# A change to a kernel

A Trainium2 kernel in raw Bass. Each change is traced through the code before it is run; then its result is given, and at the end why.

## The inputs

From the reference program:

~~~python
kernel_name = 'mk_rec_standalone_d1_rec_r8_9c35a6'
_drawn_inputs = setup_inputs
def setup_inputs(seed: int=0):
    np.random.seed(seed)
    _w = jnp.asarray
    def _rec_inputs():
        import jax
        import jax.numpy as jnp
        _rk = jax.random.key(seed)
        r_goods = -6.35064e-05 + 0.99983 * jax.random.normal(jax.random.fold_in(_rk, 1), (2048, 200, 32), jnp.float32)
        r_candidate_ad = -0.00499425 + 1.0058 * jax.random.normal(jax.random.fold_in(_rk, 2), (2048, 32), jnp.float32)
        return (r_goods, r_candidate_ad)
    r_goods, r_candidate_ad = _rec_inputs()
    def _L0_rec_setup():
        import jax, jax.numpy as jnp
        import numpy as np
        B, N, K = (1024, 200, 32)
        HID = 36
        IN_DIM = K * (K + 2)
        key = jax.random.key(seed)
        ks = jax.random.split(key, 4)
        candidate_ad = jax.random.normal(ks[0], (B, K), dtype=jnp.float32)
        goods = jax.random.normal(ks[1], (B, N, K), dtype=jnp.float32)
        W1 = jax.random.normal(ks[2], (IN_DIM, HID), dtype=jnp.float32) * (1.0 / np.sqrt(IN_DIM))
        b1 = jnp.zeros((HID,), dtype=jnp.float32)
        W2 = jax.random.normal(ks[3], (HID, 1), dtype=jnp.float32) * (1.0 / np.sqrt(HID))
        b2 = jnp.zeros((1,), dtype=jnp.float32)
        return {'candidate_ad': candidate_ad, 'goods': goods, 'W1': W1, 'b1': b1, 'W2': W2, 'b2': b2}
    _L0_rec_all = _L0_rec_setup()
    _L0_rec_in = {k: v for k, v in _L0_rec_all.items() if k in ('W1', 'b1', 'W2', 'b2')}
    del _L0_rec_all
    return {'r_goods': r_goods, 'r_candidate_ad': r_candidate_ad, 'L0_rec_W1': _L0_rec_in['W1'], 'L0_rec_b1': _L0_rec_in['b1'], 'L0_rec_W2': _L0_rec_in['W2'], 'L0_rec_b2': _L0_rec_in['b2']}
def setup_inputs(seed=0):
    import zlib
    import numpy as np
    out = dict(_drawn_inputs(seed))
    spreads = {'L0_rec_b1': (0.0, 0.352)}
    factors = {}
    for name, (base, spread) in spreads.items():
        noise = np.random.default_rng([zlib.crc32(name.encode()), seed]).standard_normal(out[name].shape)
        drawn = base * np.exp(spread * noise) if base else spread * noise
        out[name] = jnp.asarray(drawn.astype(out[name].dtype))
    for name, factor in factors.items():
        out[name] = (out[name] * factor).astype(out[name].dtype)
    return out
~~~

## The kernel

This version passes the check below.

~~~python
from contextlib import ExitStack
import concourse.bass as bass
from concourse import mybir
F32 = mybir.dt.float32
BF16 = mybir.dt.bfloat16
ALU = mybir.AluOpType
ACT = mybir.ActivationFunctionType
P = 128
B, N, K, H = 2048, 200, 32, 36
Q = 4
HALF_H = H // 2
ROWS = 3 * H + HALF_H
DUO_B = 7
U = 4
DUOS = 294
UNITS = 2 * DUOS
TILES = UNITS // U
BLOCK = 4
COL_TILES = 4
DUOS_C = BLOCK * U // 2 // COL_TILES
SLOTS = 16
TURNS = TILES // SLOTS
REST = TILES - TURNS * SLOTS
TURN_BLOCKS = SLOTS // BLOCK
BLOCKS = TURNS * TURN_BLOCKS
ACT_SLOTS = 8
BD_SLOTS = 4
SUM_LAG = 2
LAG = 9
PARTS = 3
CUT_AT = BLOCK + 2
MOVE_AT = 12
WIDE = 1
WIDE_SLOTS = 2 * BLOCK
LOAD = 1
STORE = 8
W1_CHUNKS = 6
BANK = 512
C_QMASK = 0
C_B1 = C_QMASK + Q
C_B2 = C_B1 + 2
C_W1B = C_B2 + 1
C_W1A = C_W1B + H
C_W2 = C_W1A + 2 * P
C_ALL = C_W2 + DUOS_C * 2 * 32
def build(nc, goods_t, cand_t, w1_outer, small, spread, out_t):
    with ExitStack() as ctx:
        def sb(name, shape, dt=F32):
            return ctx.enter_context(nc.sbuf_tensor(name, shape, dt))
        def ps(name, shape):
            return ctx.enter_context(nc.psum_tensor(name, shape, F32))
        def sem(name):
            return ctx.enter_context(nc.semaphore(name))
        goods = sb("goods", [P, SLOTS, U, N])
        act = sb("act", [P, ACT_SLOTS, U, N])
        wb = sb("wb", [P, H, DUOS, 2])
        bd = sb("bd", [P, BD_SLOTS, U, ROWS])
        consts = sb("consts", [P, C_ALL])
        spread_sb = sb("spread_sb", [PARTS * 32, DUOS_C * 2, P], BF16)
        bias = sb("bias", [P, DUOS, 2])
        wsum = sb("wsum", [P, TURN_BLOCKS, N])
        wide = sb("wide", [P, WIDE_SLOTS, WIDE, N])
        left = sb("left", [P, N])
        parts = sb("parts", [P, 2, PARTS, N], BF16)
        stack = sb("stack", [PARTS * 32, 2, COL_TILES, N], BF16)
        out_stage = sb("out_stage", [P, SLOTS * U])
        act_flat = act[:, :, :, :].rearrange("p t u n -> p (t u n)")
        w1_bd = act_flat[:, 0:H * P].rearrange("p (h c) -> p h c", h=H)
        cand = act_flat[:, H * P:H * P + UNITS].rearrange("p (a d) -> p a d", a=2)
        qmask = consts[:, C_QMASK:C_QMASK + Q]
        b1 = consts[:, C_B1:C_B1 + 2]
        b2 = consts[:, C_B2:C_B2 + 1]
        w1_goods = consts[:, C_W1B:C_W1B + H]
        w1_cand = consts[:, C_W1A:C_W1A + 2 * P].rearrange("p (a c) -> p a c", a=2)
        w2 = consts[:, C_W2:C_ALL].rearrange("p (v c) -> p v c", c=32)
        bias_flat = bias[:, :, :].rearrange("p d a -> p (d a)")
        z_ps = [[ps(f"z_ps{a}{b}", [P, BANK]) for b in range(2)] for a in range(2)]
        w_ps = [ps(f"w_ps{a}", [P, BANK]) for a in range(2)]
        spread_ps = [ps(f"spread_ps{a}", [P, BANK]) for a in range(2)]
        wb_ps = [z_ps[0][0], z_ps[0][1], z_ps[1][0], z_ps[1][1]]
        consts_loaded = sem("consts_loaded")
        cand_loaded = sem("cand_loaded")
        spread_loaded = sem("spread_loaded")
        w1_loaded = [sem(f"w1_loaded{i}") for i in range(W1_CHUNKS)]
        goods_loaded = [sem(f"goods_loaded{i}") for i in range(SLOTS // LOAD)]
        stack_loaded = [[sem(f"stack_loaded{i}{m}") for m in range(COL_TILES)] for i in range(2)]
        wide_loaded = [sem(f"wide_loaded{i}") for i in range(WIDE_SLOTS)]
        out_stored = [sem(f"out_stored{i}") for i in range(SLOTS // STORE)]
        wb_made = sem("wb_made")
        wb_kept = [sem("wb_kept0"), sem("wb_kept1")]
        bias_made = sem("bias_made")
        bias_kept = sem("bias_kept")
        bd_ready = sem("bd_ready")
        z_done = sem("z_done")
        act_done = sem("act_done")
        w_made = sem("w_made")
        w_kept = sem("w_kept")
        part_step = sem("part_step")
        spread_done = sem("spread_done")
        pooled = sem("pooled")
        block = ctx.enter_context(nc.Block())
        def turns(eng, step):
            for u in range(SLOTS):
                step(0, u)
            with eng.Fori(1, TURNS) as turn:
                for u in range(SLOTS):
                    step(turn, u)
        def reached(turn, u, least):
            return not isinstance(turn, int) or SLOTS * turn + u >= least
        def moved(turn, b):
            return 16 * (TURN_BLOCKS // 2 * turn + b // 2 + 1)
        def by_dma(turn, v):
            return 0 if isinstance(turn, int) and SLOTS * turn + v >= SLOTS * TURNS - BLOCK else WIDE
        @block.sync
        def _(sp):
            sp.dma_start(cand, cand_t[:, :, :]).then_inc(cand_loaded, 16)
            step_h = H // W1_CHUNKS
            for c in range(W1_CHUNKS):
                sp.dma_start(w1_bd[:, c * step_h:(c + 1) * step_h, :],
                             w1_outer[:, c * step_h:(c + 1) * step_h, :]).then_inc(w1_loaded[c], 16)
            def move(turn, b):
                sp.wait_ge(part_step, 3 * (TURN_BLOCKS * turn + b) + 3)
                for m in range(COL_TILES):
                    sp.dma_start(stack[:, b % 2, m, :],
                                 parts[32 * m:32 * m + 32, b % 2, :, :]).then_inc(stack_loaded[b % 2][m], 16)
            def widen(b, v, units):
                slot = BLOCK * (b % 2) + v
                for w in range(units):
                    row = 32 * (v % 2 * 2 + w) + DUO_B * (v // 2)
                    sp.dma_start(wide[:, slot, w, :],
                                 wsum[row:row + Q, b % TURN_BLOCKS, :].unsqueeze(1).broadcast_to([Q, K, N])
                                 ).then_inc(wide_loaded[slot], 16)
            def moves(turn, u):
                if reached(turn, u, MOVE_AT):
                    b, v = (u - MOVE_AT) // BLOCK, (u - MOVE_AT) % BLOCK
                    if v == 0:
                        move(turn, b)
                    widen(b, v, by_dma(turn, BLOCK * b + v))
            def store(turn, offset, tiles):
                tile = SLOTS * turn + offset
                sp.wait_ge(pooled, 2 * (tile + tiles))
                sp.dma_start(out_t[:, bass.ds(U * tile, U * tiles)],
                             out_stage[:, U * offset:U * (offset + tiles)]).then_inc(out_stored[offset // STORE], 16)
            def step(turn, u):
                moves(turn, u)
                if u % STORE == STORE - 1 and reached(turn, u, SLOTS):
                    store(turn - 1, u + 1 - STORE, STORE)
                if u % LOAD == 0:
                    load(turn, u, LOAD)
            def load(turn, u, tiles):
                tile = SLOTS * turn + u
                if reached(turn, u, SLOTS):
                    sp.wait_ge(pooled, 2 * (tile - SLOTS + tiles))
                sp.dma_start(goods[:, u:u + tiles, :, :].rearrange("p t s n -> p (t s n)"),
                             goods_t[:, bass.ds(tile, tiles), :].rearrange("p t n -> p (t n)")
                             ).then_inc(goods_loaded[u // LOAD], 16)
            turns(sp, step)
            for u in range(MOVE_AT + 1):
                if u < REST and u % LOAD == 0:
                    load(TURNS, u, min(LOAD, REST - u))
                moves(TURNS, u)
            store(TURNS - 1, 0, STORE)
            store(TURNS - 1, STORE, STORE)
            store(TURNS, 0, REST)
            sp.wait_ge(out_stored[0], 16 * (TURNS + 1))
            sp.wait_ge(out_stored[1], 16 * TURNS)
        @block.gpsimd
        def _(pool):
            pool.wait_ge(consts_loaded, 16)
            pool.wait_ge(wb_kept[0], H)
            pool.wait_ge(wb_kept[1], H)
            def step(turn, u):
                slot = u % BD_SLOTS
                tile = SLOTS * turn + u
                if reached(turn, u, BD_SLOTS):
                    pool.wait_ge(z_done, 2 * (tile - BD_SLOTS) + 2)
                src = wb[:, :, bass.ds(U // 2 * tile, U // 2), :].rearrange("p h d a -> p (d a) h")
                nc.gpsimd.tensor_tensor(
                    bd[:, slot, :, 0:3 * H].rearrange("p u (q h) -> p u q h", q=3),
                    src.unsqueeze(2).broadcast_to([P, U, 3, H]),
                    qmask[:, 0:3].unsqueeze(1).unsqueeze(3).broadcast_to([P, U, 3, H]), ALU.mult).then_inc(bd_ready, 1)
                for a in range(2):
                    src = wb[:, HALF_H * a:HALF_H * (a + 1), bass.ds(U // 2 * tile, U // 2), a]
                    nc.gpsimd.tensor_tensor(
                        bd[:, slot, a::2, 3 * H:ROWS], src.rearrange("p h d -> p d h"),
                        qmask[:, 3:4].unsqueeze(1).broadcast_to([P, U // 2, HALF_H]), ALU.mult).then_inc(bd_ready, 1)
            turns(pool, step)
            for u in range(REST):
                step(TURNS, u)
        @block.tensor
        def _(pe):
            pe.wait_ge(cand_loaded, 16)
            for h in range(H):
                if h % (H // W1_CHUNKS) == 0:
                    pe.wait_ge(w1_loaded[h // (H // W1_CHUNKS)], 16)
                for a in range(2):
                    if h >= 2:
                        pe.wait_ge(wb_kept[a], h - 1)
                    nc.tensor.matmul(wb_ps[2 * (h % 2) + a][:, 0:DUOS], w1_bd[:, h, :], cand[:, a, :],
                                     start=True, stop=True).then_inc(wb_made, 1)
            pe.wait_ge(consts_loaded, 16)
            for a in range(2):
                nc.tensor.matmul(spread_ps[a][:, 0:DUOS], w1_cand[:, a, :], cand[:, a, :],
                                 start=True, stop=True).then_inc(bias_made, 1)
            pe.wait_ge(spread_loaded, 16)
            pe.wait_ge(bias_kept, 2)
            def row_sums(turn, v, a, tiles=2):
                tile = SLOTS * turn + v
                k = TURN_BLOCKS * turn + v // BLOCK
                if a == 0:
                    pe.wait_ge(act_done, 2 * (tile + tiles))
                    if v % BLOCK == 0 and (not isinstance(k, int) or k >= 2):
                        pe.wait_ge(w_kept, 2 * (k - 1))
                d = v % BLOCK // 2
                short = isinstance(tile, int) and tile + 2 > TILES
                for m in range(U // 2 * tiles):
                    last = nc.tensor.matmul(w_ps[v // BLOCK % 2][32 * m:32 * m + 32, 0:N], w2[0:ROWS, 2 * d + a, :],
                                            act[0:ROWS, (v + m // 2) % ACT_SLOTS, m % 2 * 2 + a, :],
                                            start=(d == 0 and a == 0),
                                            stop=(a == 1 and (d == DUOS_C - 1 or isinstance(tile, int)
                                                              and tile + 2 * tiles > TILES)),
                                            skip_group_check=True)
                last.then_inc(w_made, 1)
            def spread_half(turn, v, half):
                tile = SLOTS * turn + v
                m, d = v % 2 * 2 + half, v % BLOCK // 2
                if v % BLOCK < 2:
                    pe.wait_ge(stack_loaded[v // BLOCK % 2][m], moved(turn, v // BLOCK))
                if not isinstance(tile, int) or tile >= 1:
                    pe.wait_ge(pooled, 2 * (tile - 1) + half + 1)
                for a in range(1 if half < by_dma(turn, v) else 0, 2):
                    last = nc.tensor.matmul(spread_ps[half][:, N * a:N * a + N], spread_sb[:, 2 * d + a, :],
                                            stack[:, (v // BLOCK) % 2, m, :], start=True, stop=True)
                last.then_inc(spread_done, 1)
            def products(turn, u, half):
                tile = SLOTS * turn + u
                if half == 0:
                    if u % LOAD == 0:
                        pe.wait_ge(goods_loaded[u // LOAD], 16 * (turn + 1))
                    pe.wait_ge(bd_ready, 3 * tile + 3)
                if reached(turn, u, 2):
                    pe.wait_ge(act_done, 2 * (tile - 2) + half + 1)
                for a in range(2):
                    last = nc.tensor.matmul(z_ps[u % 2][half][0:ROWS, N * a:N * a + N],
                                            bd[:, u % BD_SLOTS, 2 * half + a, :], goods[:, u, 2 * half + a, :],
                                            start=True, stop=True)
                last.then_inc(z_done, 1)
            def step(turn, u):
                for half in range(2):
                    if reached(turn, u, LAG):
                        spread_half(turn, u - LAG, half)
                    products(turn, u, half)
                if reached(turn, u, SUM_LAG):
                    row_sums(turn, u - 2 - u % 2, u % 2)
            turns(pe, step)
            for u in range(REST):
                step(TURNS, u)
            row_sums(TURNS, 0, 1)
            for a in range(2):
                row_sums(TURNS, 2, a, tiles=1)
            for u in range(REST, LAG + REST):
                for half in range(2):
                    spread_half(TURNS, u - LAG, half)
        @block.scalar
        def _(sc):
            sc.dma_start(consts[:, :], small[:, :]).then_inc(consts_loaded, 16)
            sc.dma_start(spread_sb[:, :, :], spread[:, :, :]).then_inc(spread_loaded, 16)
            sc.wait_ge(consts_loaded, 16)
            for h in range(H):
                sc.wait_ge(wb_made, 2 * h + 2)
                nc.scalar.activation(wb[:, h, :, 1], wb_ps[2 * (h % 2) + 1][:, 0:DUOS], ACT.Identity,
                                     bias=w1_goods[:, h:h + 1]).then_inc(wb_kept[1], 1)
            sc.wait_ge(bias_kept, 2)
            def keep(turn, b, made=BLOCK):
                sc.wait_ge(w_made, BLOCK * (TURN_BLOCKS * turn + b) + made)
                if not isinstance(turn, int) or TURN_BLOCKS * turn + b >= 2:
                    for m in range(COL_TILES):
                        sc.wait_ge(stack_loaded[b % 2][m], moved(turn, b - 2))
                for kept in (wsum[:, b % TURN_BLOCKS, :], parts[:, b % 2, 0, :]):
                    nc.scalar.activation(kept, w_ps[b % 2][:, 0:N], ACT.Identity, bias=b2).then_inc(w_kept, 1)
            def step(turn, u):
                tile = SLOTS * turn + u
                if u % 4 == 0 and reached(turn, u, ACT_SLOTS):
                    sc.wait_ge(w_made, tile + 4 - ACT_SLOTS)
                for half in range(2):
                    sc.wait_ge(z_done, 2 * tile + half + 1)
                    for a in range(2):
                        last = nc.scalar.activation(act[0:ROWS, u % ACT_SLOTS, 2 * half + a, :],
                                                    z_ps[u % 2][half][0:ROWS, N * a:N * a + N], ACT.Sigmoid,
                                                    bias=bias_flat[0:ROWS, bass.ds(U * tile + 2 * half + a, 1)])
                    last.then_inc(act_done, 1)
                first = u + 1 - CUT_AT
                if first % BLOCK == 0 and reached(turn, u, CUT_AT - 1):
                    keep(turn, first // BLOCK)
            turns(sc, step)
            for u in range(REST):
                step(TURNS, u)
            keep(TURNS, 0, REST + 1)
        @block.vector
        def _(dve):
            dve.wait_ge(consts_loaded, 16)
            for h in range(H):
                dve.wait_ge(wb_made, 2 * h + 1)
                nc.vector.tensor_scalar(wb[:, h, :, 0], wb_ps[2 * (h % 2)][:, 0:DUOS], w1_goods[:, h:h + 1], None,
                                        ALU.add).then_inc(wb_kept[0], 1)
            for a in range(2):
                dve.wait_ge(bias_made, a + 1)
                nc.vector.tensor_scalar(bias[:, :, a], spread_ps[a][:, 0:DUOS], b1[:, a:a + 1], None,
                                        ALU.add).then_inc(bias_kept, 1)
            def cut(turn, b):
                k, half = TURN_BLOCKS * turn + b, b % 2
                dve.wait_ge(w_kept, 2 * k + 2)
                nc.vector.tensor_tensor(left[:, :], wsum[:, b % TURN_BLOCKS, :], parts[:, half, 0, :], ALU.subtract).then_inc(part_step, 1)
                dve.wait_ge(part_step, 3 * k + 1)
                nc.vector.tensor_copy(parts[:, half, 1, :], left[:, :]).then_inc(part_step, 1)
                dve.wait_ge(part_step, 3 * k + 2)
                nc.vector.tensor_tensor(parts[:, half, 2, :], left[:, :], parts[:, half, 1, :],
                                        ALU.subtract).then_inc(part_step, 1)
            def visits(turn, v):
                return SLOTS // WIDE_SLOTS * turn + v // WIDE_SLOTS
            def pool_tile(turn, v):
                tile = SLOTS * turn + v
                if v % STORE == 0 and (not isinstance(tile, int) or tile >= SLOTS):
                    dve.wait_ge(out_stored[v // STORE % 2], 16 * (turn + v // SLOTS))
                for half in range(2):
                    if half < by_dma(turn, v):
                        dve.wait_ge(wide_loaded[v % WIDE_SLOTS], 16 * (WIDE * visits(turn, v) + half + 1))
                    dve.wait_ge(spread_done, 2 * tile + half + 1)
                    for a in range(2):
                        unit = 2 * half + a
                        column = v % SLOTS * U + unit
                        if half < by_dma(turn, v) and a == 0:
                            sums = wide[:, v % WIDE_SLOTS, half, :]
                        else:
                            sums = spread_ps[half][:, N * a:N * a + N]
                        last = nc.vector.tensor_tensor_reduce(
                            goods[:, v % SLOTS, unit, :], sums, goods[:, v % SLOTS, unit, :],
                            1.0, 0.0, ALU.mult, ALU.add, out_stage[:, column:column + 1])
                    last.then_inc(pooled, 1)
            def step(turn, u):
                if reached(turn, u, LAG):
                    pool_tile(turn, u - LAG)
                first = u - CUT_AT
                if first % BLOCK == 0 and reached(turn, u, CUT_AT):
                    cut(turn, first // BLOCK)
            turns(dve, step)
            for u in range(LAG + REST):
                pool_tile(TURNS, u - LAG)
                if u == CUT_AT - BLOCK:
                    cut(TURNS, -1)
                if u == REST + 1:
                    cut(TURNS, 0)
def kernel(r_goods, r_candidate_ad, L0_rec_W1, L0_rec_b1, L0_rec_W2, L0_rec_b2):
    import numpy as np
    import concourse.bacc as bacc
    from concourse.bass_utils import run_bass_kernel_spmd
    f32 = np.float32
    w1 = np.asarray(L0_rec_W1)
    b1 = np.asarray(L0_rec_b1)
    w2 = np.asarray(L0_rec_W2)[:, 0]
    w1_cand, w1_goods, w1_out = w1[:K], w1[K:2 * K], w1[2 * K:].reshape(K, K, H)
    batch_of = np.array([[DUO_B * d + (q if a == 0 else 4 + q if q < 3 else 3) for q in range(Q)]
                         for d in range(DUOS) for a in range(2)])
    goods = np.zeros((DUO_B * DUOS, N, K), f32)
    goods[:B] = np.asarray(r_goods)
    cands = np.zeros((DUO_B * DUOS, K), f32)
    cands[:B] = np.asarray(r_candidate_ad)
    goods_t = np.ascontiguousarray(goods[batch_of].transpose(1, 3, 0, 2)).reshape(P, TILES, U * N)
    cand_t = np.ascontiguousarray(
        cands[batch_of].reshape(DUOS, 2, Q, K).transpose(2, 3, 1, 0)).reshape(P, 2, DUOS)
    w1_outer = np.zeros((Q, K, H, Q, K), f32)
    w1a = np.zeros((Q, K, 2, P), f32)
    b1c = np.zeros((P, 2), f32)
    w2c = np.zeros((P, DUOS_C, 2, 32), f32)
    qmask = np.zeros((Q, K, Q), f32)
    spread = np.zeros((32, PARTS, DUOS_C, 2, Q, K), mybir.dt.np(BF16))
    for q in range(Q):
        w1_outer[q, :, :, q, :] = w1_out.transpose(0, 2, 1)
        qmask[q, :, q] = 1.0
        for a in range(2):
            hs = slice(0, H) if q < 3 else slice(HALF_H * a, HALF_H * (a + 1))
            rows = slice(H * q, H * q + H) if q < 3 else slice(3 * H, ROWS)
            w1a[q, :, a, rows] = w1_cand[:, hs]
            b1c[rows, a] = b1[hs]
            for d in range(DUOS_C):
                batch = DUO_B * d + batch_of[a, q]
                w2c[rows, d, a, batch] = w2[hs]
                spread[batch, :, d, a, q, :] = 1.0
    small = np.zeros((P, C_ALL), f32)
    small[:, C_QMASK:C_B1] = qmask.reshape(P, Q)
    small[:, C_B1:C_B2] = b1c
    small[:, C_B2] = np.asarray(L0_rec_b2)[0]
    small[:, C_W1B:C_W1A] = np.tile(w1_goods, (Q, 1))
    small[:, C_W1A:C_W2] = w1a.reshape(P, 2 * P)
    small[:, C_W2:C_ALL] = w2c.reshape(P, DUOS_C * 2 * 32)
    nc = bacc.Bacc("TRN2", target_bir_lowering=False, num_devices=1)
    arrays, args = {}, []
    for name, a in (("goods_t", goods_t), ("cand_t", cand_t), ("w1_outer", w1_outer.reshape(P, H, P)),
                    ("small", small), ("spread", spread.reshape(PARTS * 32, DUOS_C * 2, P))):
        arrays[name] = a
        args.append(nc.dram_tensor(name, a.shape, mybir.dt.from_np(a.dtype), kind="ExternalInput").ap())
    out_t = nc.dram_tensor("out_t", (P, UNITS), F32, kind="ExternalOutput").ap()
    build(nc, *args, out_t)
    r = run_bass_kernel_spmd(nc, [arrays], core_ids=[0])
    got = np.asarray(r.results[0]["out_t"]).reshape(Q, K, DUOS, 2).transpose(2, 3, 0, 1)
    batches = np.concatenate((got[:, 0], got[:, 1, 0:3]), axis=1)
    return np.ascontiguousarray(batches.reshape(DUO_B * DUOS, K)[:B])
~~~

## The check

Each version is built for the chip and then run in the instruction-level simulator with its race detector on. The run must end, and the outputs must be finite and agree with the reference within bounds. A version can fail by a data race, a semaphore race, a deadlock, NaN or inf, wrong values, a read of memory that it has not written, or a refusal by the build. The simulator fills memory that was never written with NaN and refuses most reads of bytes that still belong to an earlier tile. The race detector takes semaphore waits and drains, with what follows from them, as order. Queue order serves between TensorE's matmuls and transposes, except in the row-tile case below; on another engine it does not order a compute instruction's write after an earlier compute instruction's read, whatever the distance. It also counts as data races, when nothing orders them, two engines on one PSUM bank and 32-partition quadrant, reads included; two matmuls from different row tiles of one tiling mode into one bank and quadrant; and two Pool instructions in which different Q7 cores both read or both write the same 16 partitions, the cores being counted from each operand's start partition. A wait on an engine's compute instruction covers its earlier compute instructions. Most reads of SBUF or PSUM bytes last written under another tensor's name are refused, padding included.

## Change 1, to the kernel above

~~~diff
--- before.py
+++ after.py
@@ -26,10 +26,10 @@
 ACT_SLOTS = 8
 BD_SLOTS = 4
 SUM_LAG = 2
-LAG = 9
+LAG = 10
 PARTS = 3
 CUT_AT = BLOCK + 2
-MOVE_AT = 12
+MOVE_AT = 11
 WIDE = 1
 WIDE_SLOTS = 2 * BLOCK
 LOAD = 1
~~~

### Trace

1. The diff. Hunk line one: `LAG` 9 to 10. It shifts `spread_half(turn, u - LAG, half)` on TensorE and `pool_tile(turn, u - LAG)` on VectorE, with both tails (`range(REST, LAG + REST)`, `range(LAG + REST)`). Buffers: `stack`, `wide`, `goods`, `out_stage`, the two `spread_ps` banks; semaphores `pooled`, `spread_done`, `stack_loaded`, `wide_loaded`, `out_stored`. Line two: `MOVE_AT` 12 to 11. It shifts `move` and `widen` on the SP queue. Shapes and space do not change.

2. Constants: UNITS 588, TILES 147, TURNS 9, REST 3. Tile coverage with LAG 10: turn 0 handles tiles 0..5 at u=10..15; turn t, u=0 handles 16t-10. TensorE's remainder steps handle 134..136, its tail (u=3..12) 137..146. VectorE's tail (u=0..12) handles 134..146. No tile is lost or repeated.

3. SP coverage with MOVE_AT 11: turn 0, u=11..14 gives b=0, v=0..3; u=15 gives b=1, v=0. Turn 1, u=0 gives (-11)//4=-3, v=1, which is block 1 continued. Tail u=0..11 gives tiles 133..144, ending with b=0, v=0, block 36. `by_dma` switches at tile 140 on all three sides; the dynamic turns reach at most tile 133. Counts agree.

4. Does the new offset deadlock? `move` of block b is at SP step 4b+11; loads before it need `pooled` through tile 4b-6, VectorE step 4b+4. Its `part_step` wait needs cut b, VectorE step 4b+6, after `pool_tile` of 4b-4. That tile needs move b-1, SP step 4b+7, earlier on the queue. Each chain steps back, so no cycle. `out_stored`: v=-8 at u=2 waits 16(t-1), and v=0 at u=10 waits 16t; in the turns the stores are at SP steps 16t-1 and 16t+7, with loads before them needing only tiles pooled long before, and in the tail the `store` that tile 144 waits for comes after move 36, whose cut at u=4 precedes tile 144. Closed.

5. Is `wide` overwritten early? Widen T is at SP step T+11, after load T+10, which waits for tiles through T-6; the slot's former reader is T-8. Tail: the last load, tile 146, covers tiles through 130, but widen 139 needs 131. `move` of block 34, tail u=3, waits `part_step` 105; cut 34 is at step 142, after `pool_tile` 132. That covers 131.

6. Is `wsum` overwritten early? `keep` of b waits `w_made` through PE step 4b+5, where `spread_half` of tile 4b-5 has waited for pooled tile 4b-6. The former slot's widened tiles end at 4b-13. At block 36 the row sums follow the wait of tile 136. Closed.

7. Is `stack` overwritten early? Move b writes `stack[:, b % 2, m, :]`, last read by the matmuls of block b-2, ending at tile 4b-5. In the steady loop cut b follows `pool_tile` of 4b-4, which waited `spread_done` for 4b-4, and so for 4b-5 too. Closed for b through 35: in the tail, cut 35 is at u=2 after tile 136, and 4·35-5=135.

8. Block 36 is cut by a literal place instead: `if u == REST + 1: cut(TURNS, 0)`, u=4, step 148 rather than 150. With LAG 10 the tile pooled before it is 144+4-10=138. The requirement is 4·36-5=139. With LAG 9 it was exactly 139, so the margin was zero and is now short by one tile.

9. Which bytes? Tile 139 is v=-5: v//4=-2, so stack half 0; v%2=1, so m=2 and 3. Its `spread_half` matmuls read `stack[:, 0, 2, :]` and `stack[:, 0, 3, :]`. Move 36 has b=0 and writes `stack[:, 0, m, :]` for m=0..3. Same bytes, a read and a later DMA write.

10. Does another wait close it? SP before move 36 (tail u=11): `part_step` 108 for move 35, then `part_step` 111. No load follows u=2, widening ends with tile 139, and `store` waits come after the moves. Cut 36 waits `w_kept` from `keep(TURNS, 0, REST + 1)`, which depends on row sums issued before the tail spreads. `pool_tile` 138 waits `spread_done` 278; tile 139's halves raise it to 279 and 280. Nothing SP has observed includes them. The Trainium skill's DMA page, Rules for kernel authors, gives completion semaphores as the ordering for dependent DMAs; none here covers these matmul reads.

11. Semaphore side: `stack_loaded[0][2..3]` is waited on at tile 137, pooled before cut 36, so no semaphore race arises there. `out_stage` stores still wait on `pooled`.

12. Finding: the tail move of block 36 can overwrite the stack parts that tile 139's matmuls read, with no chain between them. Values may still come out right by timing, but the race detector judges the missing order. The forecast is a data race on `stack`, first met in the tail.

Verdict before the run: it fails with a data race (chance of passing: 4 in 100).

### Result

The version failed with a data race.

~~~text
RaceCondition: Single-core race (core 0)
WRITE(stack) without proper synchronization with prior op READ(stack) which is PE instruction #1668, but this WRITE is only synchronized with PE instructions through #1667. The current op is SDMA packets on HWDGE queue of SP (qSPDynamicHW) engines 0,1,2,3,4,5,6,7,8,9,10,11,12,13,14,15 (#456 on engine 0).
Prior Instruction I-1921 :  PE Matmult wait:S[pooled]>=277 out=[dt.float32@spread_ps0_set+200:[[512, 128], [1, 200]]] in=[dt.bfloat16@stack_set+400:[[1600, 96], [1, 200]], dt.bfloat16@spread_sb_set+384:[[512, 96], [1, 128]]] start_tensor_calc=True stop_tensor_calc=True tile_size=(128, 128) tile_position=(0, 0)  update:S[spread_done]++1
Current Instruction I-397 :  SP DMACopy out=[dt.bfloat16@stack_set+400:[[1600, 96], [1, 1], [1, 200]]] in=[dt.bfloat16@parts_set+76800:[[1200, 32], [200, 3], [1, 200]]] queue=qSPDynamicHW mode=Copy oob_is_err=True cce_op=AluOpType.bypass single_packet=False ant_dge_precooked=False  update:S[stack_loaded02]+=16
~~~

## Trying a fix

Steps 8 to 10 found it. The prior Matmult waits pooled>=277 = 2·138+1, so it is tile 139, half 0; stack+400 is m = 2 of half 0, which the DMACopy for stack_loaded02 overwrites. `cut(TURNS, 0)` must follow `pool_tile` of 139, so its literal place has to follow `LAG`.

~~~diff
--- before.py
+++ after.py
@@ -349,5 +349,5 @@
                 if u == CUT_AT - BLOCK:
                     cut(TURNS, -1)
-                if u == REST + 1:
+                if u == LAG - BLOCK - 1:
                     cut(TURNS, 0)
 def kernel(r_goods, r_candidate_ad, L0_rec_W1, L0_rec_b1, L0_rec_W2, L0_rec_b2):
~~~

The new place is u = 5, after `pool_tile` of 139 has waited spread_done 280; move 36 waits part_step 111 and so follows both halves of tile 139. Tiles through 143 need only blocks 34 and 35, whose cuts come at or before u = 2, so the delay closes no cycle. Block 36 is first needed at tile 144. The other tail reuses hold by the recount; an unseen race on another buffer is the remaining risk. Chance of passing: 93 in 100.

The patched version passed the check.

The run confirms that the order is complete with `LAG = 10` and `MOVE_AT = 11` kept; the patched version was not run on a chip. The patch cures the fault and gives up only the block 36 cut's place ahead of tile 139's pooling. `if u == CUT_AT - BLOCK:` stays literal, with one tile of margin. The forecast's "Tiles through 143 need only blocks 34 and 35" is wrong: tail tiles 134 and 135 belong to block 33. That block's cut comes earlier still, so the delay still closes no cycle.

## Why change 1 failed

The deciding rule is the check's: only semaphore waits and drains, with what follows from them, order a DMA write after a PE read. Before the change, `pool_tile` of 139 and its wait for `spread_done` 280 preceded the block 36 cut.

A chip lacks the ordering too, but tile 139's half 0 becomes eligible when tile 138's half 0 is pooled. The overwrite still needs five VectorE operations (the two reductions of tile 138's half 1 and the three of the cut) and a DMA. Whether bytes are ever lost was not run.

The trace in hindsight. Step 8 decided it, and steps 9 and 10 hold: the first names the parts at risk, the second the missing coverage. Recounted: tile coverage, the `part_step` values 105, 108 and 111, the `wide` margin (tile 130 pooled against 131 needed, closed by cut 34 after tile 132), and `stack` through block 35.

The patched version passed with both offsets of the change, so the simulator now supports steps 3 to 7 as well. It moves only the cut of step 8.

To carry over. When a pipeline lag changes, recompute every literal position in the drain code: check which consumer wait precedes each hand-placed producer step, since the steady loop's margin does not carry over to the tail.
